# A change to a kernel

A Trainium2 kernel in raw Bass. Each change is traced through the code before it is run; then its result is given, and at the end why.

## The inputs

The reference program's inputs, by name, type and shape:

~~~text
x: float32 [1024, 512]
src: int32 [16384]
dst: int32 [16384]
L0_gnn_W: float32 [512, 512]
L0_gnn_b: float32 [512]
L0_gnn_diffusion_weights: float32 [4]
L0_ffn_router_w: float32 [64, 512]
L0_ffn_bias: float32 [64]
L0_ffn_shared_w_gate: float32 [2, 256, 512]
L0_ffn_shared_w_up: float32 [2, 256, 512]
L0_ffn_shared_w_down: float32 [2, 512, 256]
L0_ffn_w_gate: float32 [64, 256, 512]
L0_ffn_w_up: float32 [64, 256, 512]
L0_ffn_w_down: float32 [64, 512, 256]
L1_gnn_wc: float32 [512, 512]
L1_gnn_wn: float32 [512, 512]
L1_gnn_bias: float32 [512]
L1_ffn_gate_w: float32 [8, 512]
L1_ffn_w1: float32 [8, 256, 512]
L1_ffn_w2: float32 [8, 512, 256]
L1_ffn_w3: float32 [8, 256, 512]
L1_ffn_sw1: float32 [256, 512]
L1_ffn_sw2: float32 [512, 256]
~~~

## The kernel

This version passes the check below. Parts that the changes do not touch are left out, as marked.

~~~python
from contextlib import ExitStack
import concourse.bass as bass
from concourse import mybir
ALU = mybir.AluOpType
ACT = mybir.ActivationFunctionType
F32 = mybir.dt.float32
F32R = mybir.dt.float32r
F16 = mybir.dt.float16
BF16 = mybir.dt.bfloat16
I32 = mybir.dt.int32
U32 = mybir.dt.uint32
X = mybir.AxisListType.X
P = 128
N = 1024
D = 512
NT = N // P
KD = D // P
NE = 16384
EC = NE // P
GROUP = 64
OHB = 16
HEAD = 5
RING = 8
STEPS = 3
OHS = NT + EC
E0 = 64
TOP = 6
CAP = N * TOP * 2 // E0
CB = CAP - P
SLOTS = E0 * CAP
F = 256
KF = F // P
GU = 2 * KD * F
WROW = GU + KF * D
SH = 2
E1 = 8
T1 = N // P + E1 - 1
EPS = 1e-5
FAR = float(1 << 20)
def build(nc, x, pairs, w0, b0, dw, rwT, rbias, sgT, suT, sdT, we0, wc, wn, b1, gwT, we1, sw1T, sw2T, out):
    xn_dram = nc.dram_tensor("xn_dram", [N, D], F32, kind="Internal").ap()
    slot_token = nc.dram_tensor("slot_token", [SLOTS, 1], F32, kind="Internal").ap()
    slot_out = nc.dram_tensor("slot_out", [SLOTS, D], F32, kind="Internal").ap()
    sorted_in = nc.dram_tensor("sorted_in", [T1 * P, D], F32, kind="Internal").ap()
    block_tot = nc.dram_tensor("block_tot", [NT, P], F32, kind="Internal").ap()
    moved = nc.dram_tensor("moved", [NE, 2], I32, kind="Internal").ap()
    sorted_out = nc.dram_tensor("sorted_out", [T1 * P, D], F32, kind="Internal").ap()
    with ExitStack() as ctx:
        def sb(name, shape, dt=F32):
            return ctx.enter_context(nc.sbuf_tensor(name, shape, dt))
        def sem(name):
            return ctx.enter_context(nc.semaphore(name))
        ps = ctx.enter_context(nc.psum_tensor("ps", [P, 8, 512], F32))
        xres = sb("xres", [P, NT, D])
        xn = sb("xn", [P, NT, D])
        with nc.sbuf_tensor("xnT", [P, KD, N], F32) as xnT:
            pass
        cur1_lo = sb("cur1_lo", [P, NT, D], F32R)
        with nc.sbuf_tensor("zone", [P, 20480], F32) as zone:
            pass
        S = sb("S", [P, NT, N], F32R)
        cur0_hi = sb("cur0_hi", [P, NT, D], F32R)
        cur0_lo = sb("cur0_lo", [P, NT, D], F32R)
        cur1_hi = sb("cur1_hi", [P, NT, D], F32R)
        cur = ((cur0_hi, cur0_lo), (cur1_hi, cur1_lo))
        mT = sb("mT", [P, NT, N], F32R)
        identr = sb("identr", [P, P], F32R)
        onesr = sb("onesr", [P, 2], F32R)
        ring = sb("ring", [P, 2, WROW])
        ident = sb("ident", [P, P])
        tri = sb("tri", [P, P], BF16)
        ones = sb("ones", [P, P], BF16)
        iota = sb("iota", [P, N], F16)
        segs = sb("segs", [P, NT * E0], BF16)
        segs8 = sb("segs8", [P, NT * E1], BF16)
# ... lines 76 to 80 left out
        b1b = sb("b1b", [P, D])
# ... lines 82 to 87 left out
        rstd = sb("rstd", [P, NT])
# ... lines 89 to 106 left out
        t1e = sb("t1e", [1, 16], I32)
# ... lines 108 to 121 left out
        small = zone[:, 17664:17920]
# ... lines 123 to 148 left out
        def table(j):
            return zone[:, 15360 + 512 * j:15872 + 512 * j]
        def by_e(t):
            return t.rearrange("p (i e) -> p i e", e=E0)
# ... lines 153 to 158 left out
        wcs = su
        s1w = zone[:, 4096:5120].rearrange("p (k n) -> p k n", k=KD)
        s2w = zone[:, 5120:6144].rearrange("p (k n) -> p k n", k=KF)
        gact = zone[:, 0:2048].rearrange("p (f n) -> p f n", f=KF)
        viol_ready, edges_final, lo_ready, lo_done, cols_done, cols_ready = [
            sem(n) for n in ("viol_ready", "edges_final", "lo_ready", "lo_done", "cols_done", "cols_ready")]
        vrow_ready, vsum_done, pairf_ready, words_ready, cnt_ready = [
            sem(n) for n in ("vrow_ready", "vsum_done", "pairf_ready", "words_ready", "cnt_ready")]
        g_dma, g_step, g_go = sem("g_dma"), sem("g_step"), sem("g_go")
        ld_x, ld_edge, ld_w0, ld_bc, ld_small = [sem(f"ld_{n}") for n in ("x", "edge", "w0", "bc", "small")]
        ld_shared, ld_c, ld_s1 = [sem(f"ld_{n}") for n in ("shared", "c", "s1")]
        const_ready = sem("const_ready")
        pool_step = sem("pool_step")
        zero_ready, zeroed = sem("zero_ready"), sem("zeroed")
        dve_step, edgef_ready = sem("dve_step"), sem("edgef_ready")
        xn_ready, tr_done, tr_evac = sem("xn_ready"), sem("tr_done"), sem("tr_evac")
        var_ready, std_ready = sem("var_ready"), sem("std_ready")
        vart_ready, stdt_ready = sem("vart_ready"), sem("stdt_ready")
        h_done, h_evac, h_hi, h_lo, h_term = [sem(n) for n in ("h_done", "h_evac", "h_hi", "h_lo", "h_term")]
# ... lines 178 to 189 left out
        xg_ready = [sem(f"xg_ready{u}") for u in range(2)]
        wgu_ready = [sem(f"wgu_ready{u}") for u in range(2)]
        wd_ready = [sem(f"wd_ready{u}") for u in range(2)]
        xt_done, xt_evac = sem("xt_done"), sem("xt_evac")
        gu_done, sil_ready, act_ready = sem("gu_done"), sem("sil_ready"), sem("act_ready")
        dn_done, oa_ready, obb_ready = sem("dn_done"), sem("oa_ready"), sem("obb_ready")
        o_stored = [sem(f"o_stored{u}") for u in range(2)]
        gat_ready = [sem(f"gat_ready{u}") for u in range(4)]
        gat_used = sem("gat_used")
        be_hi = sem("be_hi")
        be_done, be_evac, al_done, al_evac, ga_done, ga_evac = [sem(n) for n in ("be_done", "be_evac", "al_done", "al_evac", "ga_done", "ga_evac")]
        lg1_done, sel1_ready, rank1_done, t1_ready, d1i_ready = [sem(n) for n in ("lg1_done", "sel1_ready", "rank1_done", "t1_ready", "d1i_ready")]
        s1_done, s1_act, s2_done, s2_evac = [sem(n) for n in ("s1_done", "s1_act", "s2_done", "s2_evac")]
        scattered1, x1_ready = sem("scattered1"), [sem(f"x1_ready{u}") for u in range(2)]
        y1_stored = [sem(f"y1_stored{u}") for u in range(2)]
        out_ready, out_done = sem("out_ready"), sem("out_done")
        rows = lambda t: t.rearrange("(i p) d -> p i d", p=P)
        xn_rows = rows(xn_dram)
        def flags(eng, j):
            return eng.value_load(fullw[0:1, bass.ds(j, 1)], min_val=0, max_val=2 ** (RING + 2) - 1)
        H_BANKS = (2, 3, 4, 7)
        def bit(word, i):
            return (word // 2 ** i) % 2
        def by_size(eng, full, work):
            if full is None:
                work(P)
                return
            with eng.If(full > 0):
                work(CAP)
            with eng.Else():
                work(P)
        block = ctx.enter_context(nc.Block())
        @block.sync
        def _(sp):
            sp.dma_start(xres[:], rows(x)).then_inc(ld_x, 16)
            sp.dma_start(pair_i[:], pairs.rearrange("(c j) t -> c j t", j=P)).then_inc(ld_edge, 16)
            sp.dma_start(next_i[0:P - 1, :], pairs.rearrange("(c j) t -> c j t", j=P)[1:P, 0, :]).then_inc(ld_edge, 16)
            sp.dma_start(w0s, w0.rearrange("(k p) n -> p k n", p=P)).then_inc(ld_w0, 16)
            sp.dma_start(rw[:], rwT.rearrange("(k p) n -> p k n", p=P)).then_inc(ld_small, 16)
            sp.dma_start(gw[:], gwT.rearrange("(k p) n -> p k n", p=P)).then_inc(ld_small, 16)
            sp.dma_start(b0b[:], b0.partition_broadcast(P)).then_inc(ld_bc, 16)
            sp.dma_start(b1b[:], b1.partition_broadcast(P)).then_inc(ld_bc, 16)
            sp.dma_start(dwb[:], dw.partition_broadcast(P)).then_inc(ld_bc, 16)
            sp.dma_start(rb[:], rbias.partition_broadcast(P)).then_inc(ld_bc, 16)
            sp.wait_ge(zero_ready, 1)
            sp.dma_start(slot_token.rearrange("(p c) o -> p (c o)", p=P), zeros[:, 0:SLOTS // P]).then_inc(zeroed, 16)
# ... lines 236 to 239 left out
            for u in range(2):
                sp.dma_start(ring[:, u, 0:GU], we0[u, :, 0:GU]).then_inc(wgu_ready[u], 16)
                sp.dma_start(ring[:, u, GU:WROW], we0[u, :, GU:WROW]).then_inc(wd_ready[u], 16)
            sp.wait_ge(s_done, STEPS * NT)
            sp.wait_ge(s_evac, STEPS * NT)
# ... lines 245 to 253 left out
            with sp.Fori(0, E0 // 2 - 1) as g:
                e = g * 2
                for u in range(2):
                    nxt = we0[bass.ds(e + u + 2, 1)].rearrange("o p n -> p (o n)")
                    sp.wait_ge(gu_done, e + u + 1)
                    sp.dma_start(ring[:, u, 0:GU], nxt[:, 0:GU]).then_inc(wgu_ready[u], 16)
                    sp.wait_ge(dn_done, e + u + 1)
                    sp.dma_start(ring[:, u, GU:WROW], nxt[:, GU:WROW]).then_inc(wd_ready[u], 16)
            sp.wait_ge(sh_done, 2 * 4)
            sp.dma_start(wns, wn.rearrange("(k p) n -> p k n", p=P)).then_inc(ld_c, 16)
            sp.dma_start(wcs, wc.rearrange("(k p) n -> p k n", p=P)).then_inc(ld_c, 16)
            sp.wait_ge(shd_done, NT)
            sp.dma_start(s1w, sw1T.rearrange("(k p) n -> p k n", p=P)).then_inc(ld_s1, 16)
            sp.dma_start(s2w, sw2T.rearrange("(k p) n -> p k n", p=P)).then_inc(ld_s1, 16)
            sp.wait_ge(dn_done, E0)
            sp.wait_ge(t1_ready, 1)
            sp.wait_ge(scattered1, 16 * NT)
            for t in range(T1):
                u, e = t % 2, E0 + t
                ex = sp.value_load(t1e[0:1, t:t + 1], min_val=0, max_val=E1 - 1)
                own = we1[bass.ds(ex, 1)].rearrange("o p n -> p (o n)")
                if t >= 2:
                    sp.wait_ge(xt_done, e - 1)
                sp.dma_start(xg[:, u, 0:D], sorted_in[t * P:(t + 1) * P, :]).then_inc(x1_ready[u], 16)
                if t >= 2:
                    sp.wait_ge(gu_done, e - 1)
                sp.dma_start(ring[:, u, 0:GU], own[:, 0:GU]).then_inc(wgu_ready[u], 16)
                if t >= 2:
                    sp.wait_ge(dn_done, e - 1)
                sp.dma_start(ring[:, u, GU:WROW], own[:, GU:WROW]).then_inc(wd_ready[u], 16)
            for i in range(NT):
                sp.wait_ge(out_ready, i + 1)
                sp.dma_start(out[i * P:(i + 1) * P, :], xres[:, i, :]).then_inc(out_done, 16)
            sp.wait_ge(out_done, 16 * NT)
        @block.gpsimd
        def _(pool):
            steps = [0]
            def link(ins):
                steps[0] += 1
                ins.then_inc(pool_step, 1)
                pool.wait_ge(pool_step, steps[0])
# ... lines 295 to 306 left out
            pool.memset(segs[:].rearrange("p (i e) -> p i e", e=E0)[:, :, 0:1], 0.0)
            pool.memset(segs8[:].rearrange("p (i e) -> p i e", e=E1)[:, :, 0:1], 0.0).then_inc(const_ready, 1)
            pool.wait_ge(viol_ready, 1)
            bad = pool.value_load(viol[0:1, 0:1], min_val=0, max_val=NE)
            with pool.If(bad > 0):
                gs = [0]
                gd = [0]
                def done(ins):
                    gs[0] += 1
                    ins.then_inc(g_step, 1)
                    pool.wait_ge(g_step, gs[0])
                def landed(ins):
                    gd[0] += 16
                    ins.then_inc(g_dma, 16)
                    pool.wait_ge(g_dma, gd[0])
# ... lines 322 to 347 left out
                with pool.Fori(0, P) as j:
                    pool.tensor_copy(g_col, g_posi[:, bass.ds(j, 1)]).then_inc(g_step, 1)
                    pool.tensor_copy(g_pair, pair_i[:, bass.ds(j, 1), :].rearrange("p o t -> p (o t)")).then_inc(g_step, 1)
                    pool.wait_ge(g_step, j * 2 + (gs[0] + 2))
                    pool.sem_inc(g_go, 1)
                    pool.indirect_dma_start(moved, bass.IndirectOffsetOnAxis(g_col, 0), g_pair, None).then_inc(g_dma, 16)
                    pool.wait_ge(g_dma, j * 16 + (gd[0] + 16))
                    pool.sem_inc(g_go, 1)
# ... lines 356 to 359 left out
            for g in range(EC // RING):
# ... lines 361 to 363 left out
                pool.tensor_scalar(ohd[:, c, :], ohd[:, c, :], 0.0, None, ALU.is_equal).then_inc(ohd_ready, 1)
            pool.wait_ge(zeroed, 16 * (T1 + 2))
            for k in range(TOP):
                pool.wait_ge(dki_ready, k + 1)
                for i in range(NT):
                    pool.indirect_dma_start(slot_token, bass.IndirectOffsetOnAxis(dki[:, k, i:i + 1], 0), tokf[:, i:i + 1], None,
                                            bounds_check=SLOTS - 1, oob_is_err=False).then_inc(scattered, 16)
            pool.wait_ge(xn_stored, 16)
            pool.wait_ge(idx_ready, 1)
            def gather(u, e, full):
                pool.tensor_copy(colA[:, u:u + 1], idxA[:, bass.ds(e, 1)]).then_inc(col_ready, 1)
                pool.tensor_copy(colB[:, u:u + 1], idxB[:, bass.ds(e, 1)]).then_inc(col_ready, 1)
                pool.wait_ge(col_ready, (e + 1) * 2)
                pool.sem_inc(gather_go, 1)
                pool.indirect_dma_start(xg[:, u, 0:D], None, xn_dram, bass.IndirectOffsetOnAxis(colA[:, u:u + 1], 0)).then_inc(xg_ready[u], 16)
                def second(n):
                    if n > P:
                        pool.indirect_dma_start(xg[0:CB, u, D:2 * D], None, xn_dram,
                                                bass.IndirectOffsetOnAxis(colB[:, u:u + 1], 0)).then_inc(xg_ready[u], 16)
                    else:
                        pool.dma_start(xg[0:1, u, D:D + 16], xn_dram[0:1, 0:16]).then_inc(xg_ready[u], 16)
                by_size(pool, full, second)
            pool.wait_ge(full_ready, 1)
            word = flags(pool, 0)
            for i in range(RING):
                if i >= 2:
                    pool.wait_ge(xt_done, i - 1)
                gather(i % 2, i, bit(word, i))
            with pool.Fori(1, E0 // RING) as g:
                word = flags(pool, g)
                for i in range(RING):
                    pool.wait_ge(xt_done, g * RING + (i - 1))
                    gather(i % 2, g * RING + i, bit(word, i))
            for u in range(2):
                pool.wait_ge(o_stored[u], 32 * (E0 // 2))
            for j in range(NT * TOP):
                i, k = j // TOP, j % TOP
                if j >= 4:
                    pool.wait_ge(gat_used, j - 3)
                pool.indirect_dma_start(gat[:, j % 4, :], None, slot_out, bass.IndirectOffsetOnAxis(gki[:, k, i:i + 1], 0),
                                        bounds_check=SLOTS - 1, oob_is_err=False).then_inc(gat_ready[j % 4], 16)
            pool.wait_ge(d1i_ready, 1)
            for i in range(NT):
                pool.indirect_dma_start(sorted_in, bass.IndirectOffsetOnAxis(d1i[:, i:i + 1], 0), xn[:, i, :], None,
                                        bounds_check=T1 * P - 1, oob_is_err=False).then_inc(scattered1, 16)
            for u in range(2):
                pool.wait_ge(y1_stored[u], 16 * ((T1 + 1 - u) // 2))
            for i in range(NT):
                j = NT * TOP + i
                pool.wait_ge(gat_used, j - 3)
                pool.indirect_dma_start(gat[:, j % 4, :], None, sorted_out, bass.IndirectOffsetOnAxis(d1i[:, i:i + 1], 0),
                                        bounds_check=T1 * P - 1, oob_is_err=False).then_inc(gat_ready[j % 4], 16)
        @block.scalar
        def _(sc):
            def copy(o, i):
                return nc.scalar.activation(o, i, ACT.Copy)
            def evac_transposes(ln):
                if ln == 0:
                    sc.wait_ge(var_ready, 1)
                    nc.scalar.activation(rstd[:], rstd[:], ACT.Sqrt).then_inc(std_ready, 1)
                for i in range(NT):
                    if ln:
                        sc.wait_ge(vart_ready, NT * (ln - 1) + i + 1)
                        nc.scalar.activation(rstd[:, i:i + 1], rstd[:, i:i + 1], ACT.Sqrt).then_inc(stdt_ready, 1)
                    sc.wait_ge(tr_done, NT * ln + i + 1)
                    copy(xnT[:, :, i * P:(i + 1) * P], ps[:, i % 2, :].rearrange("p (k n) -> p k n", k=KD)).then_inc(tr_evac, 1)
            evac_transposes(0)
            sc.wait_ge(ld_bc, 64)
            for i in range(NT + 1):
                if i < NT:
# ... lines 434 to 448 left out
            def shared_evac(j):
                f, h = j % 4, j // 4
                sc.wait_ge(sh_done, j + 1)
                g = 4 + 2 * (j % 2)
                nc.scalar.activation(sact[:, f, h * 512:(h + 1) * 512], ps[:, g, :], ACT.Silu).then_inc(sh_sil, 1)
            sc.wait_ge(lgc_ready, 1)
            nc.scalar.activation(tmp, tmp, ACT.Exp).then_inc(ex_ready, 1)
            for j in range(8):
                shared_evac(j)
            def expert(u, e, full):
                def products(n):
                    sc.wait_ge(gu_done, e + 1)
                    nc.scalar.activation(sil[:, u, :].rearrange("p (f n) -> p f n", f=KF)[:, :, 0:n],
                                         ps[:, 2 * u, 0:KF * CAP].rearrange("p (f n) -> p f n", f=KF)[:, :, 0:n], ACT.Silu).then_inc(sil_ready, 1)
                by_size(sc, full, products)
            def expert_out(u, e, stored, full):
# ... lines 465 to 470 left out
                def second(n):
                    if n > P:
                        sc.wait_ge(obb_ready, e + 1)
                        nc.scalar.dma_start(slot_out[bass.ds(e * CAP + P, CB), :], ob[0:CB, u, D:2 * D]).then_inc(o_stored[u], 16)
                    else:
                        sc.sem_inc(o_stored[u], 16)
# ... lines 477 to 480 left out
            def step(i, e, stored, word, last=0):
                u = i % 2
                if last < 2:
                    expert(1 - u, e + 1, bit(word, i + 1))
                expert_out(u, e, stored, bit(word, i))
# ... lines 486 to 495 left out
            for i in range(NT):
                sc.wait_ge(vart_ready, NT + i + 1)
                nc.scalar.activation(rstd[:, i:i + 1], rstd[:, i:i + 1], ACT.Sqrt).then_inc(stdt_ready, 1)
                sc.wait_ge(tr_done, NT * 2 + i + 1)
                copy(xnT[:, :, i * P:(i + 1) * P], ps[:, i % 2, :].rearrange("p (k n) -> p k n", k=KD)).then_inc(tr_evac, 1)
                sc.wait_ge(be_done, i + 1)
                copy(beta_hi[:, i, :], ps[:, 2 + i % 2, :]).then_inc(be_hi, 1)
            evac_transposes(3)
            for j in range(4):
# ... lines 505 to 508 left out
            for t in range(T1):
                u, e = t % 2, E0 + t
                if t < T1 - 1:
                    expert(1 - u, e + 1, None)
                sc.wait_ge(dn_done, e + 1)
                if t >= 2:
                    sc.wait_ge(y1_stored[u], 16 * (t // 2))
                copy(ob[:, u, 0:D], ps[:, 6, :]).then_inc(oa_ready, 1)
                sc.wait_ge(oa_ready, e + 1)
                nc.scalar.dma_start(sorted_out[t * P:(t + 1) * P, :], ob[:, u, 0:D]).then_inc(y1_stored[u], 16)
        @block.vector
        def _(ve):
            v = nc.vector
            steps = [0, 0]
            def link(ins):
                steps[0] += 1
                ins.then_inc(dve_step, 1)
                ve.wait_ge(dve_step, steps[0])
            def layernorm(ln):
                for i in range(NT):
                    last = v.bn_stats(stats[:, i, :], xres[:, i, :])
                link(last)
                for i in range(NT):
                    last = v.bn_aggr(mv[:, i, :], stats[:, i, :])
                link(last)
                v.tensor_scalar(rstd[:], mv[:, :, 1], EPS, None, ALU.add).then_inc(var_ready, 1)
                ve.wait_ge(std_ready, ln + 1)
                link(v.reciprocal(rstd[:], rstd[:]))
                for i in range(NT):
                    v.tensor_scalar(xn[:, i, :], xres[:, i, :], mv[:, i, 0:1], rstd[:, i:i + 1],
                                    ALU.subtract, ALU.mult).then_inc(xn_ready, 1)
            def layernorm_tile(i):
                link(v.bn_stats(stats[:, i, :], xres[:, i, :]))
                link(v.bn_aggr(mv[:, i, :], stats[:, i, :]))
                steps[1] += 1
                v.tensor_scalar(rstd[:, i:i + 1], mv[:, i, 1:2], EPS, None, ALU.add).then_inc(vart_ready, 1)
                ve.wait_ge(stdt_ready, steps[1])
                link(v.reciprocal(rstd[:, i:i + 1], rstd[:, i:i + 1]))
                v.tensor_scalar(xn[:, i, :], xres[:, i, :], mv[:, i, 0:1], rstd[:, i:i + 1],
                                ALU.subtract, ALU.mult).then_inc(xn_ready, 1)
            def edges_to_float():
                v.tensor_copy(pair_f, pair_i[:].rearrange("c j t -> c t j"))
                link(v.tensor_scalar(blk_i, pair_i[:, :, 1], 7, None, ALU.logical_shift_right))
                link(v.tensor_copy(blk, blk_i))
            ve.wait_ge(ld_edge, 32)
            edges_to_float()
            nxt, n1, n2 = small[:, 0:1], small[:, 1:2], small[:, 2:3]
            link(v.memset(nxt, float(N)))
            link(v.tensor_copy(nxt[0:P - 1], next_i[0:P - 1, 1:2]))
            v.tensor_tensor(n1, pair_f[:, 1, P - 1:P], nxt, ALU.is_gt)
            link(v.tensor_tensor(pick[:, 0:P - 1], blk[:, 0:P - 1], blk[:, 1:P], ALU.is_gt))
            link(v.tensor_reduce(n2, pick[:, 0:P - 1], X, ALU.add))
            link(v.memset(onesf, 1.0))
            v.tensor_tensor(small[:, 3:4], n1, n2, ALU.add).then_inc(vrow_ready, 1)
            ve.wait_ge(vsum_done, 1)
            v.tensor_copy(viol[:], ps[0:1, 7, 0:1]).then_inc(viol_ready, 1)
            ve.wait_ge(ld_x, 16)
            layernorm(0)
            ve.wait_ge(const_ready, 1)
            ve.wait_ge(edges_final, 1)
            edges_to_float()
            v.tensor_scalar(diag, ident[:], blk[:, 0:1], None, ALU.mult)
            for b in range(1, NT):
                link(v.tensor_scalar(pick, blk, float(b), None, ALU.is_lt))
                link(v.tensor_reduce(small[:, 8 + b:9 + b], pick, X, ALU.add))
            v.memset(zerob, 0.0).then_inc(pairf_ready, 1)
            ve.wait_ge(cols_done, 1)
# ... lines 576 to 584 left out
            link(v.tensor_reduce(small[:, 32:48], pk, X, ALU.add))
            v.tensor_copy(words[:], small[0:1, 32:48]).then_inc(words_ready, 1)
            def evacuate_h(i):
                ve.wait_ge(h_done, i + 1)
                v.tensor_tensor(xn[:, i, :], ps[:, H_BANKS[i % 4], :], b0b[:], ALU.add).then_inc(h_evac, 1)
                if i >= 1:
                    split_h(i - 1)
            def split_h(i):
                ve.wait_ge(h_hi, i + 1)
                v.tensor_tensor(cur0_lo[:, i, :], xn[:, i, :], cur0_hi[:, i, :].bitcast(F32), ALU.subtract).then_inc(h_lo, 1)
            v.tensor_copy(identr[:], ident[:])
            v.tensor_copy(onesr[:], onesf[:, 0:2])
            ve.wait_ge(ld_bc, 64)
            for i in range(4):
                evacuate_h(i)
# ... lines 600 to 616 left out
            def onehot_src(u, h, s_):
                v.tensor_scalar(ohs[:, u, :], iota[:, h * 512:(h + 1) * 512], s_, None, ALU.is_equal).then_inc(oh_ready, 1)
# ... lines 619 to 656 left out
            def bc(t):
                return t.unsqueeze(2).broadcast_to([P, NT, E0])
            def seg_sum(o, t):
                return v.tensor_reduce(o, by_e(t), X, ALU.add)
# ... lines 661 to 688 left out
            def shared_mul(j):
                ve.wait_ge(sh_sil, j + 1)
                blk = sact[:, j % 4, j // 4 * 512:(j // 4 + 1) * 512]
                v.tensor_tensor(blk, blk, ps[:, 5 + 2 * (j % 2), :], ALU.mult).then_inc(sh_act, 1)
# ... lines 693 to 723 left out
            for i in range(NT):
                ve.wait_ge(shd_done, i + 1)
                v.scalar_tensor_tensor(xres[:, i, :], ps[:, 4 + i % 4, :], 1.0 / SH, xres[:, i, :], ALU.mult, ALU.add).then_inc(shd_evac, 1)
                if i == NT // 2 - 1:
                    ve.wait_ge(tki_tr, 1)
                    v.tensor_copy(idxA[:], ps[:, 2, 0:E0])
                    v.tensor_copy(idxB[:], ps[0:CB, 2, E0:2 * E0]).then_inc(idx_ready, 1)
            def xt_evacuate(u, e, full):
                def rows_of(n):
                    ve.wait_ge(xt_done, e + 1)
                    v.tensor_copy(xT[:, u, :].rearrange("p (b k n) -> p b k n", b=2, k=2)[:, :, :, 0:n],
                                  ps[:, 4:6, 0:2 * CAP].rearrange("p b (k n) -> p b k n", k=2)[:, :, :, 0:n]).then_inc(xt_evac, 1)
                by_size(ve, full, rows_of)
            def multiply(u, e, full):
                def products(n):
                    ve.wait_ge(sil_ready, e + 1)
                    v.tensor_tensor(act[:, u, :, 0:n], sil[:, u, :].rearrange("p (f n) -> p f n", f=KF)[:, :, 0:n],
                                    ps[:, 2 * u + 1, 0:KF * CAP].rearrange("p (f n) -> p f n", f=KF)[:, :, 0:n], ALU.mult).then_inc(act_ready, 1)
                by_size(ve, full, products)
            def second_out(u, e, stored, full):
                def rows_of(n):
                    if n > P:
                        ve.wait_ge(dn_done, e + 1)
                        if stored is not None:
                            ve.wait_ge(o_stored[u], stored)
                        v.tensor_copy(ob[0:CB, u, D:2 * D], ps[0:CB, 7, :]).then_inc(obb_ready, 1)
                    else:
                        ve.sem_inc(obb_ready, 1)
                by_size(ve, full, rows_of)
# ... lines 753 to 756 left out
            def step(i, e, stored, word, last=0):
                u = i % 2
                if last < 2:
                    multiply(1 - u, e + 1, bit(word, i + 1))
                if last < 1:
                    xt_evacuate(u, e + 2, bit(word, i + 2))
                second_out(u, e, stored, bit(word, i))
# ... lines 764 to 769 left out
            word = flags(ve, E0 // RING - 1)
            for i in range(RING):
                e = E0 - RING + i
                step(i, e, 32 * (e // 2), word, last=max(0, i - RING + 3))
            ve.wait_ge(cnt_ready, 1)
            v.reciprocal(cnt[:], cnt[:])
            def add_alpha(i):
                ve.wait_ge(al_done, i + 1)
                v.tensor_tensor(xres[:, i, :], xres[:, i, :], ps[:, 4 + i % 2, :], ALU.add).then_inc(al_evac, 1)
                ve.wait_ge(al_evac, i + 1)
                link(v.tensor_tensor(xres[:, i, :], xres[:, i, :], b1b[:], ALU.add))
            def split_beta(i):
                ve.wait_ge(be_hi, i + 1)
                v.tensor_tensor(beta_lo[:, i, :], ps[:, 2 + i % 2, :], beta_hi[:, i, :].bitcast(F32), ALU.subtract).then_inc(be_evac, 1)
            for i in range(NT):
                for k in range(TOP):
                    j = i * TOP + k
                    ve.wait_ge(gat_ready[j % 4], 16 * (j // 4 + 1))
                    if k >= 1:
                        ve.wait_ge(gat_used, j)
                    v.scalar_tensor_tensor(xres[:, i, :], gat[:, j % 4, :], gk[:, k, i:i + 1], xres[:, i, :], ALU.mult, ALU.add).then_inc(gat_used, 1)
                ve.wait_ge(gat_used, (i + 1) * TOP)
                layernorm_tile(i)
                if i >= 1:
                    split_beta(i - 1)
                    add_alpha(i - 1)
            split_beta(NT - 1)
            add_alpha(NT - 1)
            for i in range(NT):
                ve.wait_ge(ga_done, i + 1)
                v.scalar_tensor_tensor(xres[:, i, :], ps[:, 6 + i % 2, :], cnt[:, i:i + 1], xres[:, i, :], ALU.mult, ALU.add).then_inc(ga_evac, 1)
                ve.wait_ge(ga_evac, i + 1)
                layernorm_tile(i)
            W8 = NT * E1
            def t8(t):
                return t[:, 0:W8].rearrange("p (i e) -> p i e", e=E1)
            def bc8(t):
                return t.unsqueeze(2).broadcast_to([P, NT, E1])
            lg, one, cum, place = utmp[:, 0, 0:64], utmp[:, 0, 64:128], utmp[:, 0, 128:192], utmp[:, 0, 192:256]
            oneb = utmp[:, 0, 256:288].bitcast(BF16)
# ... lines 810 to 834 left out
            link(v.tensor_scalar(r1, r1, float(E1 - 1), None, ALU.min))
            v.tensor_copy(t1e[:], r1[0:1, :]).then_inc(t1_ready, 1)
            for i in range(NT):
                ve.wait_ge(s2_done, i + 1)
                v.tensor_tensor(xres[:, i, :], xres[:, i, :], ps[:, 6 + i % 2, :], ALU.add).then_inc(s2_evac, 1)
            xt_evacuate(0, E0, None)
            xt_evacuate(1, E0 + 1, None)
# ... lines 842 to 848 left out
            for i in range(NT):
                j = NT * TOP + i
                ve.wait_ge(gat_ready[j % 4], 16 * (j // 4 + 1))
                v.tensor_tensor(xres[:, i, :], xres[:, i, :], gat[:, j % 4, :], ALU.add).then_inc(out_ready, 1)
                ve.wait_ge(out_ready, i + 1)
                v.tensor_copy(red[:, 5, 0:1], red[:, 0, 0:1]).then_inc(gat_used, 1)
        @block.tensor
        def _(pe):
            t_ = nc.tensor
            def mm(o, l, r, start, stop):
                return t_.matmul(o, l, r, start=start, stop=stop)
            def tokens(k, i):
                return xnT[:, k, i * P:(i + 1) * P]
            def transpose_rows(ln, i):
                pe.wait_ge(xn_ready, NT * ln + i + 1)
                if i >= 2:
                    pe.wait_ge(tr_evac, NT * ln + i - 1)
                for k in range(KD):
                    last = t_.transpose(ps[:, i % 2, k * P:(k + 1) * P], xn[:, i, k * P:(k + 1) * P], ident[:])
                last.then_inc(tr_done, 1)
# ... lines 869 to 889 left out
            def outer(dst, src, out_, first):
                return t_.matmul(out_, dst, src, start=first, stop=False, skip_group_check=True).then_inc(oh_used, 1)
# ... lines 892 to 918 left out
                def add(o, l, r, start, stop):
                    return t_.matmul(o, l, r, start=start, stop=stop, skip_group_check=True)
# ... lines 921 to 926 left out
            def router(i):
                pe.wait_ge(s_evac, (STEPS - 1) * NT + 3)
                pe.wait_ge(tr_evac, NT + i + 1)
                for k in range(KD):
                    last = mm(ps[:, 2, i * E0:(i + 1) * E0], tokens(k, i), rw[:, k, :], k == 0, k == KD - 1)
                return last
# ... lines 933 to 952 left out
            def shared(j):
                f, h = j % 4, j // 4
                if j >= 2:
                    pe.wait_ge(sh_act, j - 1)
                for w, g in ((sg, 4 + 2 * (j % 2)), (su, 5 + 2 * (j % 2))):
                    for k in range(KD):
                        last = mm(ps[:, g, :], w[:, k, f * P:(f + 1) * P], xnT[:, k, h * 512:(h + 1) * 512], k == 0, k == KD - 1)
                last.then_inc(sh_done, 1)
# ... lines 961 to 992 left out
            pe.wait_ge(idx_ready, 1)
            def turn(u, e, n, first, full):
                pe.wait_ge((x1_ready if full is None else xg_ready)[u], n)
                if not first:
                    pe.wait_ge(xt_evac, e)
                def rows_of(n):
                    for k in range(KD):
                        o = (k % 2) * CAP
                        last = t_.transpose(ps[:, 4 + k // 2, o:o + P], xg[:, u, k * P:(k + 1) * P], ident[:])
                        if n > P:
                            last = t_.transpose(ps[:, 4 + k // 2, o + P:o + CAP], xg[0:CB, u, D + k * P:D + (k + 1) * P], ident[0:CB, 0:CB])
                    last.then_inc(xt_done, 1)
                by_size(pe, full, rows_of)
            def gate_up(u, e, n, full):
                pe.wait_ge(wgu_ready[u], n)
                pe.wait_ge(xt_evac, e + 1)
                def products(n):
                    for g in range(2):
                        for f in range(KF):
                            for k in range(KD):
                                last = mm(ps[:, 2 * u + g, f * CAP:f * CAP + n],
                                          ring[:, u, (g * KD + k) * F + f * P:(g * KD + k) * F + (f + 1) * P],
                                          xT[:, u, k * CAP:k * CAP + n], k == 0, k == KD - 1)
                    last.then_inc(gu_done, 1)
                by_size(pe, full, products)
            def down(u, e, n, first, full):
                pe.wait_ge(act_ready, e + 1)
                pe.wait_ge(wd_ready[u], n)
                if not first:
                    pe.wait_ge(oa_ready, e)
                    if full is not None:
                        pe.wait_ge(obb_ready, e)
                def products(n):
                    for o, lo, hi in ((6, 0, P), (7, P, CAP)):
                        if lo < n:
                            for f in range(KF):
                                last = mm(ps[0:hi - lo, o, :], act[:, u, f, lo:hi],
                                          ring[:, u, GU + f * D:GU + (f + 1) * D], f == 0, f == KF - 1)
                    last.then_inc(dn_done, 1)
                by_size(pe, full, products)
            pe.wait_ge(full_ready, 1)
            word = flags(pe, 0)
            turn(0, 0, 32, True, bit(word, 0))
            turn(1, 1, 32, False, bit(word, 1))
            gate_up(0, 0, 16, bit(word, 0))
            def step(i, e, gu_n, turn_n, down_n, word, first=False, last=0):
                u = i % 2
                if last < 2:
                    gate_up(1 - u, e + 1, gu_n, bit(word, i + 1))
                if last < 1:
                    turn(u, e + 2, turn_n, False, bit(word, i + 2))
                down(u, e, down_n, first, bit(word, i))
# ... lines 1045 to 1057 left out
            for i in range(NT):
# ... lines 1059 to 1065 left out
                if i >= 2:
                    pe.wait_ge(al_evac, i - 1)
                for k in range(KD):
                    last = mm(ps[:, 4 + i % 2, :], tokens(k, i), wcs[:, k, :], k == 0, k == KD - 1)
                last.then_inc(al_done, 1)
            pe.wait_ge(be_evac, NT)
            for i in range(NT):
                if i >= 2:
                    pe.wait_ge(ga_evac, i - 1)
                for b in range(NT):
                    for part, beta in enumerate((beta_hi, beta_lo)):
                        last = mm(ps[:, 6 + i % 2, :], mT[:, b, i * P:(i + 1) * P], beta[:, b, :], b + part == 0, b + part == NT)
                last.then_inc(ga_done, 1)
                if i >= 1:
                    transpose_rows(3, i - 1)
# ... lines 1081 to 1086 left out
            pe.wait_ge(ld_s1, 32)
            pe.wait_ge(al_evac, NT)
            for j in range(4):
                f, h = j % 2, j // 2
# ... lines 1091 to 1104 left out
            pe.wait_ge(s1_act, 4)
            pe.wait_ge(ga_evac, NT)
            for i in range(NT):
                if i >= 2:
                    pe.wait_ge(s2_evac, i - 1)
                for f in range(KF):
                    last = mm(ps[:, 6 + i % 2, :], gact[:, f, i * P:(i + 1) * P], s2w[:, f, :], f == 0, f == KF - 1)
                last.then_inc(s2_done, 1)
            pe.wait_ge(s2_evac, NT)
            uses = E0 // 2
            turn(0, E0, 16, False, None)
            turn(1, E0 + 1, 16, False, None)
            gate_up(0, E0, 16 * (uses + 1), None)
            for t in range(T1):
                u, e = t % 2, E0 + t
                if t < T1 - 1:
                    gate_up(1 - u, e + 1, 16 * (uses + (t + 1) // 2 + 1), None)
                if t < T1 - 2:
                    turn(u, e + 2, 16 * (t // 2 + 2), False, None)
                down(u, e, 16 * (uses + t // 2 + 1), False, None)
def kernel(**inputs):
    import numpy as np
    import concourse.bacc as bacc
    from concourse.bass_utils import run_bass_kernel_spmd
    a = {k: np.asarray(v) for k, v in inputs.items()}
    def chunked(w):
        e, k, m = w.shape
        return w.reshape(e, k // P, P, m).transpose(0, 2, 1, 3).reshape(e, P, -1)
    def turned(w):
        return w.transpose(0, 2, 1)
    arrays = {
        "x": a["x"],
        "pairs": np.stack([a["src"], a["dst"]], axis=1),
        "w0": a["L0_gnn_W"], "b0": a["L0_gnn_b"], "dw": a["L0_gnn_diffusion_weights"],
        "rwT": a["L0_ffn_router_w"].T, "rbias": a["L0_ffn_bias"],
        "sgT": a["L0_ffn_shared_w_gate"].reshape(SH * F, D).T,
        "suT": a["L0_ffn_shared_w_up"].reshape(SH * F, D).T,
        "sdT": turned(a["L0_ffn_shared_w_down"]).reshape(SH * F, D),
        "we0": np.concatenate([chunked(turned(a["L0_ffn_w_gate"])), chunked(turned(a["L0_ffn_w_up"])),
                               chunked(turned(a["L0_ffn_w_down"]))], axis=2),
        "wc": a["L1_gnn_wc"], "wn": a["L1_gnn_wn"], "b1": a["L1_gnn_bias"],
        "gwT": a["L1_ffn_gate_w"].T,
        "we1": np.concatenate([chunked(turned(a["L1_ffn_w1"])), chunked(turned(a["L1_ffn_w3"])),
                               chunked(turned(a["L1_ffn_w2"]))], axis=2),
        "sw1T": a["L1_ffn_sw1"].T, "sw2T": a["L1_ffn_sw2"].T,
    }
    arrays = {f"in_{k}": np.ascontiguousarray(v) for k, v in arrays.items()}
    nc = bacc.Bacc("TRN2", target_bir_lowering=False, num_devices=1)
    args = [nc.dram_tensor(k, v.shape, mybir.dt.from_np(v.dtype), kind="ExternalInput").ap() for k, v in arrays.items()]
    args.append(nc.dram_tensor("out", (N, D), F32, kind="ExternalOutput").ap())
    build(nc, *args)
    r = run_bass_kernel_spmd(nc, [arrays], core_ids=[0])
    return r.results[0]["out"]
~~~

## The check

Each version is built for the chip and then run in the instruction-level simulator with its race detector on. The run must end, and the outputs must be finite and agree with the reference within bounds. A version can fail by a data race, a semaphore race, a deadlock, NaN or inf, wrong values, a read of memory that it has not written, or a refusal by the build. The simulator fills memory that was never written with NaN and refuses most reads of bytes that still belong to an earlier tile. The race detector takes semaphore waits and drains, with what follows from them, as order. Queue order serves between TensorE's matmuls and transposes, except in the row-tile case below; on another engine it does not order a compute instruction's write after an earlier compute instruction's read, whatever the distance. It also counts as data races, when nothing orders them, two engines on one PSUM bank and 32-partition quadrant, reads included; two matmuls from different row tiles of one tiling mode into one bank and quadrant; and two Pool instructions in which different Q7 cores both read or both write the same 16 partitions, the cores being counted from each operand's start partition. A wait on an engine's compute instruction covers its earlier compute instructions. Most reads of SBUF or PSUM bytes last written under another tensor's name are refused, padding included.

## Change 1, to the kernel above

~~~diff
--- before.py
+++ after.py
@@ -63,6 +63,8 @@
         cur0_lo = sb("cur0_lo", [P, NT, D], F32R)
         cur1_hi = sb("cur1_hi", [P, NT, D], F32R)
         cur = ((cur0_hi, cur0_lo), (cur1_hi, cur1_lo))
+        with nc.sbuf_tensor("spare", [P, 2, WROW], F32) as spare:
+            pass
         mT = sb("mT", [P, NT, N], F32R)
         identr = sb("identr", [P, P], F32R)
         onesr = sb("onesr", [P, 2], F32R)
@@ -165,7 +167,8 @@
         vrow_ready, vsum_done, pairf_ready, words_ready, cnt_ready = [
             sem(n) for n in ("vrow_ready", "vsum_done", "pairf_ready", "words_ready", "cnt_ready")]
         g_dma, g_step, g_go = sem("g_dma"), sem("g_step"), sem("g_go")
-        ld_x, ld_edge, ld_w0, ld_bc, ld_small = [sem(f"ld_{n}") for n in ("x", "edge", "w0", "bc", "small")]
+        ld_x = [sem(f"ld_x{h}") for h in range(2)]
+        ld_edge, ld_w0, ld_bc, ld_small = [sem(f"ld_{n}") for n in ("edge", "w0", "bc", "small")]
         ld_shared, ld_c, ld_s1 = [sem(f"ld_{n}") for n in ("shared", "c", "s1")]
         const_ready = sem("const_ready")
         pool_step = sem("pool_step")
@@ -196,11 +199,12 @@
         o_stored = [sem(f"o_stored{u}") for u in range(2)]
         gat_ready = [sem(f"gat_ready{u}") for u in range(4)]
         gat_used = sem("gat_used")
-        be_hi = sem("be_hi")
+        be_hi, bias_added = sem("be_hi"), sem("bias_added")
         be_done, be_evac, al_done, al_evac, ga_done, ga_evac = [sem(n) for n in ("be_done", "be_evac", "al_done", "al_evac", "ga_done", "ga_evac")]
         lg1_done, sel1_ready, rank1_done, t1_ready, d1i_ready = [sem(n) for n in ("lg1_done", "sel1_ready", "rank1_done", "t1_ready", "d1i_ready")]
         s1_done, s1_act, s2_done, s2_evac = [sem(n) for n in ("s1_done", "s1_act", "s2_done", "s2_evac")]
         scattered1, x1_ready = sem("scattered1"), [sem(f"x1_ready{u}") for u in range(2)]
+        w1_ready = [sem(f"w1_ready{u}") for u in range(4)]
         y1_stored = [sem(f"y1_stored{u}") for u in range(2)]
         out_ready, out_done = sem("out_ready"), sem("out_done")
         rows = lambda t: t.rearrange("(i p) d -> p i d", p=P)
@@ -208,6 +212,8 @@
         def flags(eng, j):
             return eng.value_load(fullw[0:1, bass.ds(j, 1)], min_val=0, max_val=2 ** (RING + 2) - 1)
         H_BANKS = (2, 3, 4, 7)
+        def tile_buffer(t):
+            return (ring, spare)[t % 4 // 2][:, t % 2, :]
         def bit(word, i):
             return (word // 2 ** i) % 2
         def by_size(eng, full, work):
@@ -221,7 +227,8 @@
         block = ctx.enter_context(nc.Block())
         @block.sync
         def _(sp):
-            sp.dma_start(xres[:], rows(x)).then_inc(ld_x, 16)
+            for h in range(2):
+                sp.dma_start(xres[:, h * 4:(h + 1) * 4, :], rows(x)[:, h * 4:(h + 1) * 4, :]).then_inc(ld_x[h], 16)
             sp.dma_start(pair_i[:], pairs.rearrange("(c j) t -> c j t", j=P)).then_inc(ld_edge, 16)
             sp.dma_start(next_i[0:P - 1, :], pairs.rearrange("(c j) t -> c j t", j=P)[1:P, 0, :]).then_inc(ld_edge, 16)
             sp.dma_start(w0s, w0.rearrange("(k p) n -> p k n", p=P)).then_inc(ld_w0, 16)
@@ -265,22 +272,24 @@
             sp.wait_ge(shd_done, NT)
             sp.dma_start(s1w, sw1T.rearrange("(k p) n -> p k n", p=P)).then_inc(ld_s1, 16)
             sp.dma_start(s2w, sw2T.rearrange("(k p) n -> p k n", p=P)).then_inc(ld_s1, 16)
+            def tile_weights(t):
+                ex = sp.value_load(t1e[0:1, t:t + 1], min_val=0, max_val=E1 - 1)
+                if t >= 4:
+                    sp.wait_ge(dn_done, E0 + t - 3)
+                sp.dma_start(tile_buffer(t), we1[bass.ds(ex, 1)].rearrange("o p n -> p (o n)")).then_inc(w1_ready[t % 4], 16)
             sp.wait_ge(dn_done, E0)
+            sp.wait_ge(ga_done, NT)
             sp.wait_ge(t1_ready, 1)
+            tile_weights(0)
+            tile_weights(1)
             sp.wait_ge(scattered1, 16 * NT)
             for t in range(T1):
-                u, e = t % 2, E0 + t
-                ex = sp.value_load(t1e[0:1, t:t + 1], min_val=0, max_val=E1 - 1)
-                own = we1[bass.ds(ex, 1)].rearrange("o p n -> p (o n)")
+                u = t % 2
                 if t >= 2:
-                    sp.wait_ge(xt_done, e - 1)
+                    sp.wait_ge(xt_done, E0 + t - 1)
                 sp.dma_start(xg[:, u, 0:D], sorted_in[t * P:(t + 1) * P, :]).then_inc(x1_ready[u], 16)
-                if t >= 2:
-                    sp.wait_ge(gu_done, e - 1)
-                sp.dma_start(ring[:, u, 0:GU], own[:, 0:GU]).then_inc(wgu_ready[u], 16)
-                if t >= 2:
-                    sp.wait_ge(dn_done, e - 1)
-                sp.dma_start(ring[:, u, GU:WROW], own[:, GU:WROW]).then_inc(wd_ready[u], 16)
+                if t < T1 - 2:
+                    tile_weights(t + 2)
             for i in range(NT):
                 sp.wait_ge(out_ready, i + 1)
                 sp.dma_start(out[i * P:(i + 1) * P, :], xres[:, i, :]).then_inc(out_done, 16)
@@ -396,12 +405,19 @@
                     gather(i % 2, g * RING + i, bit(word, i))
             for u in range(2):
                 pool.wait_ge(o_stored[u], 32 * (E0 // 2))
+            def add_bias(i):
+                pool.wait_ge(al_evac, i + 1)
+                pool.tensor_tensor(xres[:, i, :], xres[:, i, :], b1b[:], ALU.add).then_inc(bias_added, 1)
             for j in range(NT * TOP):
                 i, k = j // TOP, j % TOP
+                if k == 3 and i >= 2:
+                    add_bias(i - 2)
                 if j >= 4:
                     pool.wait_ge(gat_used, j - 3)
                 pool.indirect_dma_start(gat[:, j % 4, :], None, slot_out, bass.IndirectOffsetOnAxis(gki[:, k, i:i + 1], 0),
                                         bounds_check=SLOTS - 1, oob_is_err=False).then_inc(gat_ready[j % 4], 16)
+            for i in range(NT - 2, NT):
+                add_bias(i)
             pool.wait_ge(d1i_ready, 1)
             for i in range(NT):
                 pool.indirect_dma_start(sorted_in, bass.IndirectOffsetOnAxis(d1i[:, i:i + 1], 0), xn[:, i, :], None,
@@ -524,17 +540,17 @@
                 steps[0] += 1
                 ins.then_inc(dve_step, 1)
                 ve.wait_ge(dve_step, steps[0])
-            def layernorm(ln):
+            def layernorm_stats():
                 for i in range(NT):
+                    ve.wait_ge(ld_x[i // 4], 16)
                     last = v.bn_stats(stats[:, i, :], xres[:, i, :])
                 link(last)
                 for i in range(NT):
                     last = v.bn_aggr(mv[:, i, :], stats[:, i, :])
                 link(last)
                 v.tensor_scalar(rstd[:], mv[:, :, 1], EPS, None, ALU.add).then_inc(var_ready, 1)
-                ve.wait_ge(std_ready, ln + 1)
-                link(v.reciprocal(rstd[:], rstd[:]))
-                for i in range(NT):
+            def normalise(tiles):
+                for i in tiles:
                     v.tensor_scalar(xn[:, i, :], xres[:, i, :], mv[:, i, 0:1], rstd[:, i:i + 1],
                                     ALU.subtract, ALU.mult).then_inc(xn_ready, 1)
             def layernorm_tile(i):
@@ -550,6 +566,7 @@
                 v.tensor_copy(pair_f, pair_i[:].rearrange("c j t -> c t j"))
                 link(v.tensor_scalar(blk_i, pair_i[:, :, 1], 7, None, ALU.logical_shift_right))
                 link(v.tensor_copy(blk, blk_i))
+            layernorm_stats()
             ve.wait_ge(ld_edge, 32)
             edges_to_float()
             nxt, n1, n2 = small[:, 0:1], small[:, 1:2], small[:, 2:3]
@@ -560,10 +577,12 @@
             link(v.tensor_reduce(n2, pick[:, 0:P - 1], X, ALU.add))
             link(v.memset(onesf, 1.0))
             v.tensor_tensor(small[:, 3:4], n1, n2, ALU.add).then_inc(vrow_ready, 1)
+            ve.wait_ge(std_ready, 1)
+            link(v.reciprocal(rstd[:], rstd[:]))
+            normalise(range(4))
             ve.wait_ge(vsum_done, 1)
             v.tensor_copy(viol[:], ps[0:1, 7, 0:1]).then_inc(viol_ready, 1)
-            ve.wait_ge(ld_x, 16)
-            layernorm(0)
+            normalise(range(4, NT))
             ve.wait_ge(const_ready, 1)
             ve.wait_ge(edges_final, 1)
             edges_to_float()
@@ -776,8 +795,6 @@
             def add_alpha(i):
                 ve.wait_ge(al_done, i + 1)
                 v.tensor_tensor(xres[:, i, :], xres[:, i, :], ps[:, 4 + i % 2, :], ALU.add).then_inc(al_evac, 1)
-                ve.wait_ge(al_evac, i + 1)
-                link(v.tensor_tensor(xres[:, i, :], xres[:, i, :], b1b[:], ALU.add))
             def split_beta(i):
                 ve.wait_ge(be_hi, i + 1)
                 v.tensor_tensor(beta_lo[:, i, :], ps[:, 2 + i % 2, :], beta_hi[:, i, :].bitcast(F32), ALU.subtract).then_inc(be_evac, 1)
@@ -797,6 +814,7 @@
             add_alpha(NT - 1)
             for i in range(NT):
                 ve.wait_ge(ga_done, i + 1)
+                ve.wait_ge(bias_added, i + 1)
                 v.scalar_tensor_tensor(xres[:, i, :], ps[:, 6 + i % 2, :], cnt[:, i:i + 1], xres[:, i, :], ALU.mult, ALU.add).then_inc(ga_evac, 1)
                 ve.wait_ge(ga_evac, i + 1)
                 layernorm_tile(i)
@@ -1003,21 +1021,23 @@
                             last = t_.transpose(ps[:, 4 + k // 2, o + P:o + CAP], xg[0:CB, u, D + k * P:D + (k + 1) * P], ident[0:CB, 0:CB])
                     last.then_inc(xt_done, 1)
                 by_size(pe, full, rows_of)
-            def gate_up(u, e, n, full):
-                pe.wait_ge(wgu_ready[u], n)
+            def gate_up(u, e, n, full, tile=0):
+                w = ring[:, u, :] if full is not None else tile_buffer(tile)
+                pe.wait_ge(wgu_ready[u] if full is not None else w1_ready[tile % 4], n)
                 pe.wait_ge(xt_evac, e + 1)
                 def products(n):
                     for g in range(2):
                         for f in range(KF):
                             for k in range(KD):
                                 last = mm(ps[:, 2 * u + g, f * CAP:f * CAP + n],
-                                          ring[:, u, (g * KD + k) * F + f * P:(g * KD + k) * F + (f + 1) * P],
+                                          w[:, (g * KD + k) * F + f * P:(g * KD + k) * F + (f + 1) * P],
                                           xT[:, u, k * CAP:k * CAP + n], k == 0, k == KD - 1)
                     last.then_inc(gu_done, 1)
                 by_size(pe, full, products)
-            def down(u, e, n, first, full):
+            def down(u, e, n, first, full, tile=0):
+                w = ring[:, u, :] if full is not None else tile_buffer(tile)
                 pe.wait_ge(act_ready, e + 1)
-                pe.wait_ge(wd_ready[u], n)
+                pe.wait_ge(wd_ready[u] if full is not None else w1_ready[tile % 4], n)
                 if not first:
                     pe.wait_ge(oa_ready, e)
                     if full is not None:
@@ -1027,7 +1047,7 @@
                         if lo < n:
                             for f in range(KF):
                                 last = mm(ps[0:hi - lo, o, :], act[:, u, f, lo:hi],
-                                          ring[:, u, GU + f * D:GU + (f + 1) * D], f == 0, f == KF - 1)
+                                          w[:, GU + f * D:GU + (f + 1) * D], f == 0, f == KF - 1)
                     last.then_inc(dn_done, 1)
                 by_size(pe, full, products)
             pe.wait_ge(full_ready, 1)
@@ -1111,17 +1131,16 @@
                     last = mm(ps[:, 6 + i % 2, :], gact[:, f, i * P:(i + 1) * P], s2w[:, f, :], f == 0, f == KF - 1)
                 last.then_inc(s2_done, 1)
             pe.wait_ge(s2_evac, NT)
-            uses = E0 // 2
             turn(0, E0, 16, False, None)
             turn(1, E0 + 1, 16, False, None)
-            gate_up(0, E0, 16 * (uses + 1), None)
+            gate_up(0, E0, 16, None, tile=0)
             for t in range(T1):
                 u, e = t % 2, E0 + t
                 if t < T1 - 1:
-                    gate_up(1 - u, e + 1, 16 * (uses + (t + 1) // 2 + 1), None)
+                    gate_up(1 - u, e + 1, 16 * ((t + 1) // 4 + 1), None, tile=t + 1)
                 if t < T1 - 2:
                     turn(u, e + 2, 16 * (t // 2 + 2), False, None)
-                down(u, e, 16 * (uses + t // 2 + 1), False, None)
+                down(u, e, 16 * (t // 4 + 1), False, None, tile=t)
 def kernel(**inputs):
     import numpy as np
     import concourse.bacc as bacc
~~~

### Trace

1. Hunks in order.
 - Adds `spare`, [P, 2, WROW] F32, opened and closed just before `mT`.
 - `ld_x` becomes two semaphores.
 - Adds `bias_added` and `w1_ready[0..3]`, then `tile_buffer(t)` over `ring` and `spare`.
 - SP loads `xres` in two halves. Layer 1 weights go through `tile_weights`, one DMA per tile, with a new wait on `ga_done`.
 - Pool gains `add_bias(i)` on `xres` and `b1b`, inside the `gat` loop.
 - DVE: `layernorm` is split into `layernorm_stats` (before the edge work) and `normalise` in two groups around the `viol` copy (bank 7).
 - `add_alpha` loses its bias add and two waits; the ga loop gains a wait on `bias_added`.
 - PE: `gate_up` and `down` take `w` and the semaphore by `full`; the tile calls get new counts.

2. Place of `spare`. WROW = 2·4·256 + 2·512 = 3072, so `spare` takes 2·3072·4 = 24576 bytes. It is closed at once, and `mT` (8·1024·4 = 32768 bytes) is opened next. The same form puts `zone` (81920 bytes) over `S` plus three `cur` tensors (32768 + 3·16384 = 81920). So `spare` lies inside `mT` and the total does not grow. Does anything read `mT` after `spare` is written? The printed last readers are the ga matmuls, and `last.then_inc(ga_done, 1)` fires per tile. SP does `sp.wait_ge(ga_done, NT)` before any tile weight. TensorE matmuls complete in order, so count 8 covers all of them. Views in the left-out lines are not shown; `mT` has to stay live to this point, which leaves little reason for a view on it.

3. Names. `tile_buffer(2)` is `spare[:, 0, :]` and `tile_buffer(3)` is `spare[:, 1, :]`. The DMA writes all 3072 columns under `spare`; PE reads columns 0..2047 and 2048..3071 of the same view. No byte is read that was last written as `mT`.

4. Weight ring, SP side, T1 = 15. Before the loop come tiles 0 and 1 (ring), after `dn_done` >= 64. Trip t = 0 loads x0, then tile 2; t = 1 loads x1, then tile 3. At t = 2, `xt_done` >= 65, x2, then tile 4 waits `dn_done` >= 64+4-3 = 65, which is tile 0's down. Tile 0's gate_up is earlier on PE, so ring slot 0 is free. Middle, t = 7: tile 9 waits `dn_done` >= 70, the down of tile 5, same slot (9 % 4 = 1). Last, t = 12: tile 14 waits 75, the down of tile 10. Trips 13 and 14 load only x. All 15 tiles are loaded.

5. PE counts. gate_up(t+1) waits 16·((t+1)//4+1) on `w1_ready[(t+1)%4]`; down(t) waits 16·(t//4+1). Tile 4: 32 on semaphore 0. Tile 14: 64 on semaphore 2, which gets tiles 2, 6, 10, 14 = 64. Can two DMAs on one semaphore be in flight together? Tile 4's is issued only after tile 0's down, which had already waited for 16. So no partial count can be mistaken.

6. Could SP and PE wait on each other? At trip t SP waits for down(t-2). On PE that follows gate_up(t-1) and turn(t). Weights t-1 went out at trip t-3, or before the loop, and x t was issued just before the wait in trip t. The up-front `ga_done` wait needs only PE, DVE, ScalarE, Pool and SP loads already issued (`ld_c` precedes it). No cycle forms.

7. Pool bias. `pool.tensor_tensor(xres[:, i, :], xres[:, i, :], b1b[:], ALU.add)` has only SBUF operands, legal for Pool, and each core stays in its own 16 partitions. Who orders `b1b`? Pool has no printed `ld_bc` wait, but DVE did `ve.wait_ge(ld_bc, 64)` long before the first `al_evac`, and Pool waits on `al_evac`. The same wait covers DVE's alpha write and its earlier reads of that tile.

8. Pool progress. `add_bias(i-2)` stands before gather (i, 3). For i = 2, j = 15: it waits `al_evac` >= 1. DVE does `add_alpha(0)` at the end of its trip 1, needing gathers up to j = 11, already issued. For i = 7, `add_bias(5)` waits 6, reached at the end of trip 6, with gathers up to 41. Tiles 6 and 7 come after all 48 gathers, and `add_alpha(7)` needs no more. The increments total 8, and the ga loop waits `bias_added` i+1 before touching the tile.

9. Waits removed from `add_alpha`: the `al_evac` wait and a `link`. Did they protect anything besides the bias add? Suspect: `xn` normalisation of tile 7 reads `xres[7]`, then `add_alpha(7)` writes it, and queue order does not order that write. `add_alpha(7)` waits `al_done` >= 8. Those matmuls use `tokens(k, 7)`, the `xnT` columns evacuated from the transpose that waited on `xn_ready`, and the normalisation carries that increment. The read is covered through PE and ScalarE. The same chain holds for each i. The sum order per element, alpha then bias then neighbour term, is unchanged.

10. Early layer norm. Tile i's stats wait `ld_x[i//4]` >= 16, one DMA each. `link` covers stats and aggregates, `var_ready` lets ScalarE take Sqrt, and `std_ready` >= 1 precedes `reciprocal`, which is linked. ScalarE's first act is that Sqrt, so no stall. `rstd` is a tensor of its own. `mv` must now survive the edge work; its declaration is left out, so a clash is neither shown nor assumed.

11. Bank 7. Formerly no `xn_ready` came before the copy `v.tensor_copy(viol[:], ps[0:1, 7, 0:1])`. Now increments 1..4 come before it, and `H_BANKS` gives h tile 3 to bank 7. Can PE write h(3) while DVE still reads the bank? The tile's inputs need only increments 1..4. The PE order of transposes and h matmuls is in the left-out lines. If transpose 4 is queued before h(3), its wait `xn_ready` >= 5 covers the copy, since that increment comes from `normalise(range(4, NT))`. If h(3) came directly after transpose 3, that wait would not cover the copy. The printed ScalarE code evacuates all eight transposes with `evac_transposes(0)` before touching h, and the printed ga loop also runs its transposes in a lagged order; both suit h running at least one transpose behind. An h(3) ahead of transpose 4 would have PE wait at once on the evacuation it just caused.

12. Does the vsum matmul still run? The old DVE waited `vsum_done` before any `xn_ready`, so PE must issue it ahead of the transposes. `vrow_ready` is still incremented before DVE waits on `std_ready`. This closes.

13. Weighing. The counts, buffer reuse and Pool hand-over all close on printed lines. The riskiest new access is the `viol` read of bank 7 against h(3), closed by `xn_ready` >= 5 provided transpose 4 precedes h(3) on PE. The `spare` writes over `mT` are closed by `sp.wait_ge(ga_done, NT)`. No fault follows from the printed lines, so the forecast is a pass, with a bank 7 race as the leading alternative.

Verdict before the run: it passes the check (chance of passing: 80 in 100).

### Result

The version passed the check.

## Why change 1 passed

A near version failed with a semaphore race:

~~~text
SemaphoreRace: DVE (I-2678) waits for semaphore $114 ld_x >= 16, which can be met by SP (I-52) (incremented it to 16) and also by SP (I-53) (incremented it to 32): on hardware the wait may pass after either.
~~~

From that version to this one:

~~~diff
--- before.py
+++ after.py
@@ -168,5 +168,6 @@
             sem(n) for n in ("vrow_ready", "vsum_done", "pairf_ready", "words_ready", "cnt_ready")]
         g_dma, g_step, g_go = sem("g_dma"), sem("g_step"), sem("g_go")
-        ld_x, ld_edge, ld_w0, ld_bc, ld_small = [sem(f"ld_{n}") for n in ("x", "edge", "w0", "bc", "small")]
+        ld_x = [sem(f"ld_x{h}") for h in range(2)]
+        ld_edge, ld_w0, ld_bc, ld_small = [sem(f"ld_{n}") for n in ("edge", "w0", "bc", "small")]
         ld_shared, ld_c, ld_s1 = [sem(f"ld_{n}") for n in ("shared", "c", "s1")]
         const_ready = sem("const_ready")
@@ -228,5 +229,5 @@
         def _(sp):
             for h in range(2):
-                sp.dma_start(xres[:, h * 4:(h + 1) * 4, :], rows(x)[:, h * 4:(h + 1) * 4, :]).then_inc(ld_x, 16)
+                sp.dma_start(xres[:, h * 4:(h + 1) * 4, :], rows(x)[:, h * 4:(h + 1) * 4, :]).then_inc(ld_x[h], 16)
             sp.dma_start(pair_i[:], pairs.rearrange("(c j) t -> c j t", j=P)).then_inc(ld_edge, 16)
             sp.dma_start(next_i[0:P - 1, :], pairs.rearrange("(c j) t -> c j t", j=P)[1:P, 0, :]).then_inc(ld_edge, 16)
@@ -542,5 +543,5 @@
             def layernorm_stats():
                 for i in range(NT):
-                    ve.wait_ge(ld_x, 16 * (1 + i // 4))
+                    ve.wait_ge(ld_x[i // 4], 16)
                     last = v.bn_stats(stats[:, i, :], xres[:, i, :])
                 link(last)
~~~

The split load of `xres` is where this change could most easily have broken. SP issues two DMAs back to back, and DVE starts `bn_stats` on tiles 0 to 3 while the second may still be in flight. Each half has its own semaphore: `.then_inc(ld_x[h], 16)` against `ve.wait_ge(ld_x[i // 4], 16)`. Only one DMA ever raises each semaphore, so 16 can mean only that this half has landed.

The near version put both halves on one `ld_x` and waited `16 * (1 + i // 4)`. Its first wait, `ld_x >= 16`, could be met by SP (I-52) or by SP (I-53), as the message says. The deciding rule comes from that message and from the Trainium skill's DMA page: a DMA's 16 increments come from engines that finish independently. Two DMAs in flight on one semaphore can therefore fill the count between them before the first has landed. On a chip (not run), tiles 0 to 3 could be read stale.

The weight semaphores keep the same rule. `w1_ready[t % 4]` is raised again only after `sp.wait_ge(dn_done, E0 + t - 3)`, and the down product counted there had already waited for the slot's previous load. The bytes of `spare` lie inside `mT` and are guarded by `sp.wait_ge(ga_done, NT)`.

The trace in hindsight. The forecast held. Step 10 closes the place the near version broke: "Tile i's stats wait `ld_x[i//4]` >= 16, one DMA each". It gives no reason why a shared count would fail; step 5 asks that question only for the weights and closes it rightly.

Two statements were checked again, and both hold. Step 2 says "The printed last readers are the ga matmuls", which stands. Step 8 says "reached at the end of trip 6, with gathers up to 41": `add_alpha(5)` does run at the end of trip 6, whose last gather is j = 6·6 + 5 = 41, and `add_bias(5)` stands before j = 45, so the step is sound.

Step 11 rested on left-out PE lines and inferred their order; the pass settles that bank 7 doubt for the simulator only. Step 10 left `mv`'s declaration open, likewise.

To carry over. When one load is split into several DMAs that are in flight together, check that each part has its own semaphore, or that nothing waits for less than the full total. A wait for 16 on a semaphore that such DMAs share does not show which part has landed.
